# A change to a kernel

A Trainium2 kernel in Tile for eight cores. Each change is traced through the code before it is run; then its result is given, and at the end why.

## The inputs

From the reference program:

~~~python
kernel_name = 'mk_adj_resnorm_d2_adj_512_10e2f9'
_drawn_inputs = setup_float32
def setup_float32(seed: int = 0):
    np.random.seed(seed)
    _w = jnp.asarray
    def _rec_inputs():
        import jax
        import jax.numpy as jnp
        _gk = jax.random.key(0)
        x = -0.0005207 + 1.001 * jax.random.normal(jax.random.fold_in(_gk, 1), (16, 1024, 512), jnp.float32)
        _w = (1.0 + jnp.arange(1024, dtype=jnp.float32)) ** -0.5
        _w = _w / _w.mean()
        _pij = jnp.clip(0.015625 * _w[:, None] * _w[None, :], 0.0, 1.0)
        _a = jax.random.uniform(jax.random.fold_in(_gk, 2), (16, 1024, 1024)) < _pij
        _a = jnp.logical_or(_a, jnp.eye(1024, dtype=bool))
        _af = _a.astype(jnp.float32)
        adj = _af
        return x, adj
    x, adj = _rec_inputs()
    def _L0_gnn_setup():
        import jax, jax.numpy as jnp
        import numpy as np
        N = 4096
        F_IN = 512
        UNITS = 64
        HEADS = 8
        NEG_BIG = -10000000000.0
        key = jax.random.key(0)
        ks = jax.random.split(key, 7)
        X = jax.random.normal(ks[0], (1, N, F_IN), dtype=jnp.float32)
        A = (jax.random.uniform(ks[1], (1, N, N)) < 0.008).astype(jnp.float32)
        A = jnp.maximum(A, jnp.eye(N, dtype=jnp.float32)[None])
        glorot = lambda k, shp: jax.random.uniform(k, shp, jnp.float32, -1.0, 1.0) * jnp.sqrt(6.0 / (shp[-2] + shp[-1]))
        W = glorot(ks[2], (HEADS, F_IN, UNITS))
        b = jnp.zeros((HEADS, UNITS), dtype=jnp.float32)
        a_self = glorot(ks[3], (HEADS, UNITS, 1))[..., 0]
        a_neigh = glorot(ks[4], (HEADS, UNITS, 1))[..., 0]
        return {'X': X, 'A': A, 'W': W, 'b': b, 'a_self': a_self, 'a_neigh': a_neigh}
    _L0_gnn_all = _L0_gnn_setup()
    _L0_gnn_in = {k: v for k, v in _L0_gnn_all.items() if k in ('W', 'b', 'a_self', 'a_neigh', )}
    del _L0_gnn_all
    def _L1_gnn_setup():
        import jax, jax.numpy as jnp
        import numpy as np
        EPS = 1e-06
        key = jax.random.key(0)
        k1, k2, k3 = jax.random.split(key, 3)
        B, N, F, O = (8, 4096, 512, 512)
        x = jax.random.normal(k1, (B, N, F), dtype=jnp.float32)
        adj = jax.random.uniform(k2, (B, N, N), dtype=jnp.float32)
        W = jax.random.normal(k3, (O, 2 * F), dtype=jnp.float32) * (1.0 / np.sqrt(2 * F))
        return {'x': x, 'adj': adj, 'W': W}
    _L1_gnn_all = _L1_gnn_setup()
    _L1_gnn_in = {k: v for k, v in _L1_gnn_all.items() if k in ('W', )}
    del _L1_gnn_all
    return {
        "x": x,
        "adj": adj,
        "L0_gnn_W": _L0_gnn_in["W"],
        "L0_gnn_b": _L0_gnn_in["b"],
        "L0_gnn_a_self": _L0_gnn_in["a_self"],
        "L0_gnn_a_neigh": _L0_gnn_in["a_neigh"],
        "L1_gnn_W": _L1_gnn_in["W"],
    }
def setup_float32(seed=0):
    import zlib
    import numpy as np
    out = dict(_drawn_inputs(seed))
    spreads = {'L0_gnn_b': (0.0, 0.1)}
    factors = {}
    for name, (base, spread) in spreads.items():
        noise = np.random.default_rng([zlib.crc32(name.encode()), seed]).standard_normal(out[name].shape)
        drawn = base * np.exp(spread * noise) if base else spread * noise
        out[name] = jnp.asarray(drawn.astype(out[name].dtype))
    for name, factor in factors.items():
        out[name] = (out[name] * factor).astype(out[name].dtype)
    return out
def setup_inputs():
    return {k: jnp.asarray(v).astype(jnp.bfloat16) for k, v in setup_float32(0).items()}
~~~

## The kernel

This version passes the check below.

~~~python
from concourse import mybir, bass
from concourse.libnrt import PhysicalAddress, get_dma_mask_from_physical, logical_to_physical_core_id
from concourse.masks import make_identity
bf16 = mybir.dt.bfloat16
f32 = mybir.dt.float32
ALU = mybir.AluOpType
AF = mybir.ActivationFunctionType
ENG = mybir.EngineType
N, F, H, U = 1024, 512, 8, 64
NT, KT = N // 128, F // 128
NG = 2
TYPES = {0: "DMDMDMDM", 1: "DMDMDMDM"}
POOL = {"D": (0,), "M": (0, 1)}
ORDER = {"D": (1, 2, 3, 0), "M": (2, 3, 0, 1)}
TBUFS = {"D": 5, "M": 7}
BOUND = 50.0
def heads_of(g, kinds):
    return [h for h in range(H) if TYPES[g][h] in kinds]
def merge(main, side, start=0.0, end=1.0):
    n, m = len(main), len(side)
    k = 0
    for i, c in enumerate(main):
        c()
        due = m if end <= start else int(m * min(1.0, max(0.0, ((i + 1) / n - start) / (end - start))) + 1e-9)
        while k < due:
            side[k]()
            k += 1
    while k < m:
        side[k]()
        k += 1
def input_shard_spec():
    c = ("core_a", "core_b", "hbm")
    return {"x": (c, None, None), "adj": (c, None, None)}
def order_after(tc, later, earlier):
    tc.add_manual_dep(later.ins, earlier.ins.name,
                      mybir.DependencyInfo(mybir.DependencyClass.NoSync, mybir.DependencyReason.DATA),
                      reason="first matmul of the bank clears it")
def kernel(tc, ins, outs):
    nc = tc.nc
    x_d, adj_d, out = ins["x"], ins["adj"], outs[0]
    W0_d, b_d, as_d, an_d, W1_d = (ins["L0_gnn_W"], ins["L0_gnn_b"], ins["L0_gnn_a_self"], ins["L0_gnn_a_neigh"],
                                   ins["L1_gnn_W"])
    V, S, G, T_ = nc.vector, nc.scalar, nc.gpsimd, nc.tensor
    recv = nc.dram_tensor("recv", [7, NG * NT, 128, F], bf16)
    r_dram = nc.dram_tensor("r_rows", [NG, H, N], bf16)
    n_dram = nc.dram_tensor("n_rows", [NG, H, N], f32)
    with (
        tc.sbuf_pool(name="const", bufs=1) as cp,
        tc.sbuf_pool(name="big", bufs=1) as bp,
        tc.sbuf_pool(name="work", bufs=2) as wp,
        tc.sbuf_pool(name="small", bufs=4) as sp,
        tc.psum_pool(name="pg", bufs=4) as pg,
        tc.psum_pool(name="po", bufs=4) as po,
    ):
        ident = cp.tile([128, 128], bf16, name="ident")
        make_identity(nc, ident[:])
        ones = cp.tile([128, 128], bf16, name="ones")
        G.memset(ones[:], 1.0)
        eps_t = cp.tile([128, 1], f32, name="eps")
        G.memset(eps_t[:], 1e-5)
        brow = cp.tile([1, H * U], bf16, name="brow")
        a_s = cp.tile([128, 4], bf16, name="a_s")
        a_n = cp.tile([128, 4], bf16, name="a_n")
        ablk = cp.tile([128, 72], bf16, name="ablk")
        W0 = cp.tile([128, KT, H, U], bf16, name="W0")
        x_t = [bp.tile([128, NT, F], bf16, name="x%d" % g) for g in range(NG)]
        def load_x(g, eng):
            for q in range(2):
                eng.dma_start(out=x_t[g][:, 4 * q:4 * q + 4, :],
                              in_=x_d[g, 512 * q:512 * q + 512, :].rearrange("(t p) f -> p t f", p=128))
        a_nat = {}
        def load_a(g, eng):
            for ib in range(NT):
                a_nat[g, ib] = wp.tile([128, N], bf16, name="anat", bufs=10)
                eng.dma_start(out=a_nat[g, ib][:], in_=adj_d[g, ib * 128:ib * 128 + 128, :])
        for kt in range(KT):
            nc.sync.dma_start(out=W0[:, kt, :, :],
                                in_=W0_d[:, kt * 128:kt * 128 + 128, :].rearrange("h p u -> p h u"))
        nc.gpsimd.dma_start(out=a_s[:], in_=as_d[:, :].rearrange("(a b) u -> (b u) a", b=2))
        nc.gpsimd.dma_start(out=a_n[:], in_=an_d[:, :].rearrange("(a b) u -> (b u) a", b=2))
        nc.gpsimd.dma_start(out=brow[:], in_=b_d[:, :].rearrange("(o h) u -> o (h u)", o=1))
        load_x(0, nc.sync)
        load_x(1, nc.sync)
        load_a(0, nc.sync)
        W1n = [wp.tile([128, 2, 2 * F], bf16, name="TD", bufs=5) for _ in range(2)]
        for q in range(2):
            nc.sync.dma_start(out=W1n[q][:],
                              in_=W1_d[256 * q:256 * q + 256, :].rearrange("(t p) f -> p t f", p=128))
        G.memset(ablk[:], 0.0)
        for b in range(2):
            G.tensor_copy(out=ablk[64 * b:64 * b + 64, b:b + 55:18], in_=a_s[64 * b:64 * b + 64, :])
            G.tensor_copy(out=ablk[64 * b:64 * b + 64, 8 + b:8 + b + 55:18], in_=a_n[64 * b:64 * b + 64, :])
        Wa = cp.tile([128, KT, 16], bf16, name="Wa")
        Wl = cp.tile([128, KT, 16], bf16, name="Wl")
        def make_wa():
            W0T = wp.tile([128, 4, F], bf16, name="TD", bufs=5)
            for hp in range(4):
                ps = pg.tile([128, F], bf16, name="g")
                for kt in range(KT):
                    T_.transpose(ps[:, kt * 128:kt * 128 + 128], W0[:, kt, 2 * hp:2 * hp + 2, :], ident[:])
                (S.copy if hp % 2 else V.tensor_copy)(out=W0T[:, hp, :], in_=ps[:])
            ps = pg.tile([128, KT, 16], f32, name="g")
            first = None
            for kt in range(KT):
                for hp in range(4):
                    mm = T_.matmul(ps[:, kt, :], lhsT=W0T[:, hp, kt * 128:kt * 128 + 128],
                                   rhs=ablk[:, 16 * hp:16 * hp + 16], start=first is None, stop=kt == 3 and hp == 3)
                    if first is not None:
                        order_after(tc, mm, first)
                    first = mm
            V.tensor_copy(out=Wa[:], in_=ps[:])
            V.tensor_tensor(out=Wl[:], in0=ps[:], in1=Wa[:], op=ALU.subtract)
        xT, w_, iw_, vv_, r_, AT, fv, R_ = {}, {}, {}, {}, {}, {}, {}, {}
        top = cp.tile([128, NG], f32, name="top")
        def x_transpose(g):
            xT[g] = bp.tile([128, KT, N], bf16, name="xT", bufs=2)
            for q in range(4):
                ps = pg.tile([128, KT, 256], bf16, name="g")
                for it in range(2):
                    for kt in range(KT):
                        T_.transpose(ps[:, kt, it * 128:it * 128 + 128],
                                     x_t[g][:, 2 * q + it, kt * 128:kt * 128 + 128], ident[:])
                (S.copy if q % 2 else V.tensor_copy)(out=xT[g][:, :, 256 * q:256 * q + 256], in_=ps[:])
        def scalars(g):
            ps = pg.tile([128, NT, 16], f32, name="g")
            prev = None
            for it in range(NT):
                for kt in range(KT):
                    mm = T_.matmul(ps[:, it, :], lhsT=xT[g][:, kt, it * 128:it * 128 + 128], rhs=Wa[:, kt, :],
                                   start=prev is None, stop=it == NT - 1 and kt == KT - 1)
                    if prev is not None:
                        order_after(tc, mm, prev)
                    prev = mm
            V.tensor_reduce(out=top[:, g:g + 1], in_=ps[:], axis=mybir.AxisListType.XY, op=ALU.max,
                            apply_absolute_value=True)
            sc = cp.tile([128, NT, 16], f32, name="sc%d" % g)
            V.tensor_scalar(out=sc[:], in0=ps[:], scalar1=BOUND, scalar2=-BOUND, op0=ALU.min, op1=ALU.max)
            r_[g] = cp.tile([128, NT, H], bf16, name="r%d" % g)
            w_[g] = cp.tile([128, NT, H], f32, name="w%d" % g)
            iw_[g] = cp.tile([128, NT, H], f32, name="iw%d" % g)
            vv_[g] = cp.tile([128, NT, H], f32, name="vv%d" % g)
            S.activation(out=r_[g][:], in_=sc[:, :, 0:8], func=AF.Exp, scale=-0.8)
            S.activation(out=w_[g][:], in_=sc[:, :, 8:16], func=AF.Exp, scale=0.8)
            S.activation(out=iw_[g][:], in_=sc[:, :, 8:16], func=AF.Exp, scale=-0.8)
            S.activation(out=vv_[g][:], in_=sc[:, :, 8:16], func=AF.Exp, scale=0.2)
            for h in range(H):
                pass
            V.tensor_tensor(out=vv_[g][:, :, 1:8:2], in0=vv_[g][:, :, 1:8:2], in1=w_[g][:, :, 1:8:2], op=ALU.mult)
        def r_rows(g):
            rr = wp.tile([H, N], bf16, name="rr", bufs=1)
            ps = pg.tile([H, N], bf16, name="g")
            for it in range(NT):
                T_.transpose(ps[:, it * 128:it * 128 + 128], r_[g][:, it, :], ident[:])
            S.copy(out=rr[:], in_=ps[:])
            nc.sync.dma_start(out=r_dram[g], in_=rr[:])
        def load_r(g):
            for h in range(H):
                if TYPES[g][h] != "P":
                    R_[g, h] = wp.tile([128, N], bf16, name="R", bufs=8)
                    nc.sync.dma_start(out=R_[g, h][:], in_=r_dram[g, h:h + 1, :].broadcast_to([128, N]))
        def exact_attention(g):
            sn = cp.tile([128, NT, 16], f32, name="sn")
            fh = cp.tile([128, NT, U], bf16, name="fh")
            with tc.For_i(0, NT, 1) as it:
                ps = pg.tile([128, 16], f32, name="g")
                for kt in range(KT):
                    for Wp in (Wa, Wl):
                        T_.matmul(ps[:], lhsT=xT[g][:, kt, bass.ds(it * 128, 128)], rhs=Wp[:, kt, :],
                                  start=kt == 0 and Wp is Wa, stop=kt == KT - 1 and Wp is Wl)
                V.tensor_copy(out=sn[:, bass.ds(it, 1), :], in_=ps[:].unsqueeze(1))
            for h in range(H):
                nc.sync.dma_start(out=n_dram[g, h].rearrange("(t p) -> p t", p=128), in_=sn[:, :, 8 + h])
            with tc.For_i(0, H, 1) as h:
                with tc.For_i(0, NT, 1) as jt:
                    ps = pg.tile([128, U], f32, name="g")
                    T_.matmul(ps[:], lhsT=ones[0:1, :], rhs=brow[:, bass.ds(h * U, U)], start=True, stop=False)
                    for kt in range(KT):
                        T_.matmul(ps[:], lhsT=xT[g][:, kt, bass.ds(jt * 128, 128)], rhs=W0[:, kt, bass.ds(h, 1), :],
                                  start=False, stop=kt == KT - 1)
                    V.tensor_copy(out=fh[:, bass.ds(jt, 1), :], in_=ps[:].unsqueeze(1))
                nb = wp.tile([128, N], f32, name="TM", bufs=7)
                nc.sync.dma_start(out=nb[:], in_=n_dram[g, bass.ds(h, 1), :].broadcast_to([128, N]))
                with tc.For_i(0, NT, 1) as it:
                    am = wp.tile([128, N], bf16, name="TM", bufs=7)
                    nc.sync.dma_start(out=am[:], in_=adj_d[g, bass.ds(it * 128, 128), :])
                    e = wp.tile([128, N], f32, name="TM", bufs=7)
                    mk = wp.tile([128, N], f32, name="TM", bufs=7)
                    p = wp.tile([128, N], bf16, name="diag")
                    pT = wp.tile([128, NT, 128], bf16, name="diag")
                    one = sp.tile([128, 4], f32, name="one")
                    V.tensor_copy(out=one[:, 0:1].unsqueeze(2), in_=sn[:, bass.ds(it, 1), bass.ds(h, 1)])
                    S.activation(out=e[:], in_=nb[:], func=AF.Identity, bias=one[:, 0:1])
                    V.scalar_tensor_tensor(out=e[:], in0=e[:], scalar=0.2, in1=e[:], op0=ALU.mult, op1=ALU.max)
                    V.tensor_scalar(out=mk[:], in0=am[:], scalar1=1e10, scalar2=-1e10, op0=ALU.mult, op1=ALU.add)
                    V.tensor_tensor(out=e[:], in0=e[:], in1=mk[:], op=ALU.add)
                    V.tensor_reduce(out=one[:, 1:2], in_=e[:], axis=mybir.AxisListType.X, op=ALU.max, negate=True)
                    S.activation(out=p[:], in_=e[:], func=AF.Exp, bias=one[:, 1:2], accum_out=one[:, 2:3])
                    V.reciprocal(out=one[:, 3:4], in_=one[:, 2:3])
                    ps = pg.tile([128, NT, 128], bf16, name="g")
                    for jt in range(NT):
                        T_.transpose(ps[:, jt, :], p[:, jt * 128:jt * 128 + 128], ident[:])
                    V.tensor_copy(out=pT[:], in_=ps[:])
                    ps = pg.tile([128, U], f32, name="g")
                    for jt in range(NT):
                        T_.matmul(ps[:], lhsT=pT[:, jt, :], rhs=fh[:, jt, :], start=jt == 0, stop=jt == NT - 1)
                    hb = sp.tile([128, 1, U], bf16, name="hx", bufs=1)
                    V.tensor_scalar(out=hb[:, 0, :], in0=ps[:], scalar1=one[:, 3:4], scalar2=0.0, op0=ALU.mult,
                                    op1=ALU.max)
                    xs = x_t[g][:, bass.ds(it, 1), bass.ds(h * U, U)]
                    V.tensor_tensor(out=xs, in0=xs, in1=hb[:], op=ALU.add)
        cnt = cp.tile([1, 1], mybir.dt.int32, name="cnt")
        def count_bad():
            bad = cp.tile([128, NG], bf16, name="bad")
            V.tensor_scalar(out=bad[:], in0=top[:], scalar1=BOUND, scalar2=None, op0=ALU.is_gt)
            ps = pg.tile([1, NG], f32, name="g")
            T_.matmul(ps[:], lhsT=ones[:, 0:1], rhs=bad[:], start=True, stop=True)
            tot = cp.tile([1, 1], f32, name="tot")
            V.tensor_reduce(out=tot[:], in_=ps[:], axis=mybir.AxisListType.X, op=ALU.add)
            V.tensor_copy(out=cnt[:], in_=tot[:])
        def guard():
            val = nc.values_load(cnt[0:1, 0:1], min_val=0, max_val=128 * NG)
            with tc.If(val > 0):
                for g in range(NG):
                    exact_attention(g)
                for g in range(NG):
                    V.memset(xT[g][:], 0.0)
                V.memset(brow[:], 0.0)
                V.memset(fv[0][:, :, :, 0:U], 0.0)
        def at_chunks(g):
            AT[g] = bp.tile([128, NT, N], bf16, name="AT%d" % g)
            def tr(ib):
                ps = pg.tile([128, NT, 128], bf16, name="g")
                for jt in range(NT):
                    T_.transpose(ps[:, jt, :], a_nat[g, ib][:, jt * 128:jt * 128 + 128], ident[:])
                (V.tensor_copy if g == 0 and ib % 2 else S.copy)(out=AT[g][:, :, ib * 128:ib * 128 + 128], in_=ps[:])
            return [lambda ib=ib: tr(ib) for ib in range(NT)]
        def feat_chunks(g):
            fv[g] = bp.tile([128, NT, H, U + 1], bf16, name="fv", bufs=2)
            def one(jt):
                V.tensor_copy(out=fv[g][:, jt, :, U:U + 1], in_=vv_[g][:, jt, :].unsqueeze(2))
                ps = pg.tile([128, H, U], f32, name="g")
                T_.matmul(ps[:], lhsT=ones[0:1, :], rhs=brow[:], start=True, stop=False)
                for kt in range(KT):
                    T_.matmul(ps[:], lhsT=xT[g][:, kt, jt * 128:jt * 128 + 128], rhs=W0[:, kt, :, :], start=False,
                              stop=kt == KT - 1)
                V.tensor_tensor(out=fv[g][:, jt, :, 0:U], in0=ps[:],
                                in1=vv_[g][:, jt, :].unsqueeze(2).broadcast_to([128, H, U]), op=ALU.mult)
            return [lambda jt=jt: one(jt) for jt in range(NT)]
        rdeg, deg, uT = {}, {}, {}
        def head_chunks(g, h):
            kind = TYPES[g][h]
            st = {}
            def acc(it, lhsT, rhs, stop):
                b = it // 4
                mm = T_.matmul(st["O"][b][:, it % 4, 0:rhs.shape[-1]], lhsT=lhsT, rhs=rhs, start=b not in st,
                               stop=stop and it % 4 == 3)
                if b in st:
                    order_after(tc, mm, st[b])
                st[b] = mm
            st["T"] = {}
            def make(q):
                Tt = st["T"][q] = wp.tile([128, 2, N], bf16, name="T" + kind, bufs=TBUFS[kind])
                for e in range(2):
                    jt = 2 * q + e
                    if kind == "M":
                        S.activation(out=Tt[:, e, :], in_=R_[g, h][:], func=AF.Relu, bias=-1.0,
                                     scale=iw_[g][:, jt, h:h + 1])
                    else:
                        V.tensor_scalar(out=Tt[:, e, :], in0=R_[g, h][:], scalar1=w_[g][:, jt, h:h + 1],
                                        scalar2=None, op0=ALU.max)
                eng = G if q in POOL[kind] else V
                eng.tensor_tensor(out=Tt[:], in0=Tt[:], in1=AT[g][:, 2 * q:2 * q + 2, :], op=ALU.mult)
            def use(n):
                q = ORDER[kind][n]
                if n == 0:
                    st["O"] = [po.tile([128, 4, U + 1], f32, name="O") for _ in range(2)]
                Tt = st["T"].pop(q)
                for e in range(2):
                    jt = 2 * q + e
                    for it in range(NT):
                        sl = slice(it * 128, it * 128 + 128)
                        if kind != "D":
                            acc(it, AT[g][:, jt, sl], fv[g][:, jt, h, :], False)
                        acc(it, Tt[:, e, sl], fv[g][:, jt, h, :], n == 3 and e == 1)
                if n == 3:
                    O = st["O"]
                    rec = sp.tile([128, NT], f32, name="rec")
                    hb = sp.tile([128, NT, U], bf16, name="hb", bufs=2)
                    for b in range(2):
                        bs = slice(4 * b, 4 * b + 4)
                        V.reciprocal(out=rec[:, bs].unsqueeze(2), in_=O[b][:, :, 64:65])
                        V.scalar_tensor_tensor(out=hb[:, bs, :], in0=O[b][:, :, 0:64], scalar=0.0,
                                               in1=rec[:, bs].unsqueeze(2).broadcast_to([128, 4, U]),
                                               op0=ALU.max, op1=ALU.mult)
                        xs = x_t[g][:, bs, h * U:h * U + U]
                        V.tensor_tensor(out=xs, in0=xs, in1=hb[:, bs, :], op=ALU.add)
            return [lambda q=q: make(q) for q in range(4)], [lambda n=n: use(n) for n in range(4)]
        def degrees(g):
            deg[g] = cp.tile([128, NT], f32, name="deg%d" % g)
            rdeg[g] = cp.tile([128, NT], f32, name="rdeg%d" % g)
            ps = pg.tile([128, NT], f32, name="g")
            prev = None
            for it in range(NT):
                for jt in range(NT):
                    mm = T_.matmul(ps[:, it:it + 1], lhsT=AT[g][:, jt, it * 128:it * 128 + 128], rhs=ones[:, 0:1],
                                   start=prev is None, stop=it == NT - 1 and jt == NT - 1)
                    if prev is not None:
                        order_after(tc, mm, prev)
                    prev = mm
            V.tensor_scalar(out=deg[g][:], in0=ps[:], scalar1=1e-6, scalar2=None, op0=ALU.max)
            V.reciprocal(out=rdeg[g][:], in_=deg[g][:])
        def u_transpose(g, kt):
            if kt == 0:
                uT[g] = bp.tile([128, KT, N], bf16, name="xT", bufs=2)
            ps = pg.tile([128, N], bf16, name="g")
            for it in range(NT):
                T_.transpose(ps[:, it * 128:it * 128 + 128], x_t[g][:, it, kt * 128:kt * 128 + 128], ident[:])
            S.copy(out=uT[g][:, kt, :], in_=ps[:])
        def att_chunks():
            heads = [[head_chunks(g, h) for h in (2 * k, 2 * k + 1)] for g in range(NG) for k in range(KT)]
            chunks = [[], []]
            chunks[0] = list(heads[0][1][0])
            chunks[0].insert(2, heads[0][0][0][0])
            late = None
            for n, (D, M) in enumerate(heads):
                g = n // KT
                for q in range(4):
                    if q < 3:
                        chunks[g].append(D[0][q + 1])
                    elif n + 1 < len(heads):
                        chunks[g].append(heads[n + 1][0][0][0])
                    if n + 1 < len(heads):
                        chunks[g].append(heads[n + 1][1][0][q])
                    chunks[g].append(D[1][q])
                    chunks[g].append(M[1][q])
                    if q == 1 and late:
                        chunks[g].append(late)
                        late = None
                late = lambda g=g, kt=n % KT: u_transpose(g, kt)
                if n % KT == KT - 1:
                    chunks[g].append(late)
                    late = None
            return chunks
        W1T = cp.tile([128, 8, F], bf16, name="W1T")
        def centre_w1():
            sums = cp.tile([128, 8], f32, name="w1s")
            junk = sp.tile([128, F], bf16, name="tt", bufs=3)
            for q in range(2):
                for t in range(2):
                    for hf in range(2):
                        c = 4 * q + 2 * t + hf
                        S.activation(out=junk[:], in_=W1n[q][:, t, hf * F:hf * F + F], func=AF.Copy,
                                     accum_out=sums[:, c:c + 1])
            V.tensor_scalar(out=sums[:], in0=sums[:], scalar1=1.0 / F, scalar2=None, op0=ALU.mult)
            for q in range(2):
                for t in range(2):
                    for hf in range(2):
                        c = 4 * q + 2 * t + hf
                        wsl = W1n[q][:, t, hf * F:hf * F + F]
                        V.tensor_scalar(out=wsl, in0=wsl, scalar1=sums[:, c:c + 1], scalar2=None, op0=ALU.subtract)
        def w1_transpose(q):
            for kt in (2 * q, 2 * q + 1):
                ps = pg.tile([128, F], bf16, name="g")
                for ob in range(4):
                    T_.transpose(ps[:, ob * 128:ob * 128 + 128], W1n[ob // 2][:, ob % 2, kt * 128:kt * 128 + 128], ident[:])
                S.copy(out=W1T[:, kt, :], in_=ps[:])
        def layer1_chunks(g, ot):
            st = {"t1": {}}
            def stats(b):
                if b == 0:
                    st["mv"] = sp.tile([128, NT, 2], f32, name="mv0", bufs=1)
                    for n in ("rs", "sd", "dr", "q", "e1"):
                        st[n] = sp.tile([128, NT], f32, name=n + "0", bufs=1)
                mv = st["mv"]
                bs = slice(4 * b, 4 * b + 4)
                for it in range(4 * b, 4 * b + 4):
                    bt = sp.tile([128, 6], f32, name="st")
                    V.bn_stats(out=bt[:], in_=x_t[g][:, it, :])
                    V.bn_aggr(out=mv[:, it, :], in_=bt[:])
                sd, rs, dr, q, e1 = (st[n][:, bs] for n in ("sd", "rs", "dr", "q", "e1"))
                S.activation(out=sd.unsqueeze(2), in_=mv[:, bs, 1:2], func=AF.Sqrt, bias=eps_t[:])
                V.reciprocal(out=rs, in_=sd)
                V.tensor_tensor(out=dr, in0=deg[g][:, bs], in1=rs, op=ALU.mult)
                V.tensor_tensor(out=q, in0=rdeg[g][:, bs], in1=sd, op=ALU.mult)
                V.tensor_scalar(out=e1.unsqueeze(2), in0=mv[:, bs, 1:2], scalar1=1e-5, scalar2=1e-5, op0=ALU.add,
                                op1=ALU.mult)
                if b == 1:
                    st["y"] = bp.tile([128, NT, F], bf16, name="fv", bufs=2)
            def proj(t, off):
                ps = pg.tile([128, F], f32, name="g")
                for kt in range(KT):
                    T_.matmul(ps[:], lhsT=uT[g][:, kt, t * 128:t * 128 + 128], rhs=W1T[:, off + kt, :],
                              start=kt == 0, stop=kt == KT - 1)
                return ps
            def ymm(jt):
                S.activation(out=st["y"][:, jt, :], in_=proj(jt, KT)[:], func=AF.Copy, scale=st["rs"][:, jt:jt + 1])
            def z1mm(it):
                st["t1"][it] = sp.tile([128, F], bf16, name="t1", bufs=4)
                S.activation(out=st["t1"][it][:], in_=proj(it, 0)[:], func=AF.Copy, scale=st["dr"][:, it:it + 1])
            def zmm(it):
                sl = slice(it * 128, it * 128 + 128)
                ps = pg.tile([128, F], f32, name="g")
                T_.matmul(ps[:], lhsT=ident[:], rhs=st["t1"][it][:], start=True, stop=False)
                for jt in range(NT):
                    T_.matmul(ps[:], lhsT=AT[g][:, jt, sl], rhs=st["y"][:, jt, :], start=False, stop=jt == NT - 1)
                tt = sp.tile([128, F], bf16, name="tt", bufs=3)
                S.activation(out=tt[:], in_=ps[:], func=AF.Relu, scale=st["q"][:, it:it + 1])
                V.tensor_tensor(out=tt[:], in0=tt[:], in1=x_t[g][:, it, :], op=ALU.add)
                bt = sp.tile([128, 6], f32, name="st")
                mv = sp.tile([128, 2], f32, name="mv1")
                V.bn_stats(out=bt[:], in_=tt[:])
                V.bn_aggr(out=mv[:], in_=bt[:])
                rs = sp.tile([128, 1], f32, name="rs1")
                S.activation(out=rs[:], in_=mv[:, 1:2], func=AF.Sqrt, bias=st["e1"][:, it:it + 1])
                V.reciprocal(out=rs[:], in_=rs[:])
                V.tensor_scalar(out=ot[it][:, :], in0=tt[:], scalar1=mv[:, 0:1], scalar2=rs[:], op0=ALU.subtract,
                                op1=ALU.mult)
            z1 = [lambda t=t: z1mm(t) for t in range(NT)]
            z2 = [lambda t=t: zmm(t) for t in range(NT)]
            mixed = z1[:4] + [c for t in range(4) for c in (z2[t], z1[t + 4])] + z2[4:]
            return [lambda: stats(0), lambda: stats(1)] + [lambda t=t: ymm(t) for t in range(NT)] + mixed
        ot = {0: [wp.tile([128, F], bf16, name="ot%d" % i, bufs=1) for i in range(NT)]}
        at0 = at_chunks(0)
        with tc.manual_schedule(engines={ENG.PE, ENG.Activation, ENG.DVE}):
            warm = wp.tile([128, F], bf16, name="rr", bufs=1)
            V.memset(warm[:], 0.0)
            ps = pg.tile([128, F], f32, name="g")
            for _ in range(11):
                T_.matmul(ps[:], lhsT=warm[:, 0:128], rhs=warm[:], start=True, stop=True)
            make_wa()
            x_transpose(0)
            scalars(0)
            f0 = feat_chunks(0)
            f0[0]()
            r_rows(0)
            f0[1]()
            x_transpose(1)
            scalars(1)
            f0[2]()
            r_rows(1)
            count_bad()
            for c in f0[3:4] + at0[:4]:
                c()
        tc.no_sync_barrier()
        guard()
        load_r(0)
        for c in f0[4:5] + at0[4:6] + f0[5:6] + at0[6:] + f0[6:] + [centre_w1]:
            c()
        load_a(1, nc.sync)
        load_r(1)
        att = att_chunks()
        merge(att[0], feat_chunks(1) + [lambda: degrees(0)] + [lambda q=q: w1_transpose(q) for q in range(4)]
              + at_chunks(1) + [lambda: degrees(1)], 0.0, 0.7)
        merge(att[1], layer1_chunks(0, ot[0]), 0.0, 0.75)
        ot1 = [wp.tile([128, 4, F], bf16, name="TD", bufs=5) for _ in range(2)]
        ot[1] = [ot1[i // 4][:, i % 4, :] for i in range(NT)]
        for c in layer1_chunks(1, ot[1]):
            c()
        send(tc, nc, out, recv, ot)
def send(tc, nc, out, recv, ot):
    npc = NG * NT
    tiles = [ot[g][t] for g in range(NG) for t in range(NT)]
    with tc.collective(replica_groups=[list(range(8))], shared_outs=[recv[:, :, :, :]], sems=npc // 2) as cc:
        for arm in tc.SwitchCoreId([ENG.Pool, ENG.SP], n=256):
            r = arm.logical % 8
            base = arm.logical - r
            me = int(arm) % 128
            dst = logical_to_physical_core_id(base, arm.node_id_4, trn_type="TRN2")
            if r:
                pa = PhysicalAddress.from_phys(dst, node_id=arm.node_id_4)
                mask = get_dma_mask_from_physical(me, dst)
                for i in range(npc):
                    cc.remote_dma(recv[r - 1, i], tiles[i][:, :], remote_sem=cc.sems[i // 2], pid=pa.pnc,
                                  routing_id=pa.rid, dma_engine_mask=mask)
            else:
                cc.wait_entry_barrier(synchronizes=[recv[:, :, :, :]])
                n = 0
                for k in range(1, 8):
                    src = logical_to_physical_core_id(base + k, arm.node_id_4, trn_type="TRN2")
                    n += bin(get_dma_mask_from_physical(src, dst)).count("1")
                for i in range(0, npc, 2):
                    for t in (i, i + 1):
                        nc.sync.dma_start(out=out[t // 8, (t % 8) * 128:(t % 8) * 128 + 128, :], in_=tiles[t][:, :])
                    cc.wait_inc(cc.sems[i // 2], 2 * n, acquire=[recv[:, i:i + 2]])
                    for t in (i, i + 1):
                        nc.sync.dma_start(out=out[2 + t // 8:16:2, (t % 8) * 128:(t % 8) * 128 + 128, :],
                                          in_=recv[:, t])
~~~

## The check

Each version is built for the chip and then run in the instruction-level simulator with its race detector on. The run must end, and the outputs must be finite and agree with the reference within bounds. A version can fail by a data race, a semaphore race, a deadlock, NaN or inf, wrong values, a read of memory that it has not written, or a refusal by the build. The simulator fills memory that was never written with NaN and refuses most reads of bytes that still belong to an earlier tile. Tile gives a tile its slot at its first write; tiles of one tag take their slots in the order in which the code first writes them, while other ready work may be reordered; a deadlock over slots is found when the kernel is built. The race detector takes semaphore waits and drains, with what follows from them, as order. Queue order serves between TensorE's matmuls and transposes, except in the row-tile case below; on another engine it does not order a compute instruction's write after an earlier compute instruction's read, whatever the distance. It also counts as data races, when nothing orders them, two engines on one PSUM bank and 32-partition quadrant, reads included; two matmuls from different row tiles of one tiling mode into one bank and quadrant; and two Pool instructions in which different Q7 cores both read or both write the same 16 partitions, the cores being counted from each operand's start partition. A wait on an engine's compute instruction covers its earlier compute instructions. Most reads of SBUF or PSUM bytes last written under another tensor's name are refused, padding included.

## Change 1, to the kernel above

~~~diff
--- before.py
+++ after.py
@@ -80,12 +80,13 @@
         nc.gpsimd.dma_start(out=a_n[:], in_=an_d[:, :].rearrange("(a b) u -> (b u) a", b=2))
         nc.gpsimd.dma_start(out=brow[:], in_=b_d[:, :].rearrange("(o h) u -> o (h u)", o=1))
         load_x(0, nc.sync)
+        load_a(0, nc.sync)
         load_x(1, nc.sync)
-        load_a(0, nc.sync)
-        W1n = [wp.tile([128, 2, 2 * F], bf16, name="TD", bufs=5) for _ in range(2)]
-        for q in range(2):
-            nc.sync.dma_start(out=W1n[q][:],
-                              in_=W1_d[256 * q:256 * q + 256, :].rearrange("(t p) f -> p t f", p=128))
+        W1n = []
+        def load_w1():
+            for ob in range(4):
+                W1n.append(wp.tile([128, 2 * F], bf16, name="anat", bufs=10))
+                nc.sync.dma_start(out=W1n[ob][:], in_=W1_d[128 * ob:128 * ob + 128, :])
         G.memset(ablk[:], 0.0)
         for b in range(2):
             G.tensor_copy(out=ablk[64 * b:64 * b + 64, b:b + 55:18], in_=a_s[64 * b:64 * b + 64, :])
@@ -183,18 +184,18 @@
                 with tc.For_i(0, NT, 1) as it:
                     am = wp.tile([128, N], bf16, name="TM", bufs=7)
                     nc.sync.dma_start(out=am[:], in_=adj_d[g, bass.ds(it * 128, 128), :])
-                    e = wp.tile([128, N], f32, name="TM", bufs=7)
-                    mk = wp.tile([128, N], f32, name="TM", bufs=7)
+                    both = bp.tile([128, 2, N], f32, name="fv", bufs=2)
+                    e, mk = both[:, 0, :], both[:, 1, :]
                     p = wp.tile([128, N], bf16, name="diag")
                     pT = wp.tile([128, NT, 128], bf16, name="diag")
                     one = sp.tile([128, 4], f32, name="one")
                     V.tensor_copy(out=one[:, 0:1].unsqueeze(2), in_=sn[:, bass.ds(it, 1), bass.ds(h, 1)])
-                    S.activation(out=e[:], in_=nb[:], func=AF.Identity, bias=one[:, 0:1])
-                    V.scalar_tensor_tensor(out=e[:], in0=e[:], scalar=0.2, in1=e[:], op0=ALU.mult, op1=ALU.max)
-                    V.tensor_scalar(out=mk[:], in0=am[:], scalar1=1e10, scalar2=-1e10, op0=ALU.mult, op1=ALU.add)
-                    V.tensor_tensor(out=e[:], in0=e[:], in1=mk[:], op=ALU.add)
-                    V.tensor_reduce(out=one[:, 1:2], in_=e[:], axis=mybir.AxisListType.X, op=ALU.max, negate=True)
-                    S.activation(out=p[:], in_=e[:], func=AF.Exp, bias=one[:, 1:2], accum_out=one[:, 2:3])
+                    S.activation(out=e, in_=nb[:], func=AF.Identity, bias=one[:, 0:1])
+                    V.scalar_tensor_tensor(out=e, in0=e, scalar=0.2, in1=e, op0=ALU.mult, op1=ALU.max)
+                    V.tensor_scalar(out=mk, in0=am[:], scalar1=1e10, scalar2=-1e10, op0=ALU.mult, op1=ALU.add)
+                    V.tensor_tensor(out=e, in0=e, in1=mk, op=ALU.add)
+                    V.tensor_reduce(out=one[:, 1:2], in_=e, axis=mybir.AxisListType.X, op=ALU.max, negate=True)
+                    S.activation(out=p[:], in_=e, func=AF.Exp, bias=one[:, 1:2], accum_out=one[:, 2:3])
                     V.reciprocal(out=one[:, 3:4], in_=one[:, 2:3])
                     ps = pg.tile([128, NT, 128], bf16, name="g")
                     for jt in range(NT):
@@ -319,15 +320,14 @@
         def att_chunks():
             heads = [[head_chunks(g, h) for h in (2 * k, 2 * k + 1)] for g in range(NG) for k in range(KT)]
             chunks = [[], []]
-            chunks[0] = list(heads[0][1][0])
-            chunks[0].insert(2, heads[0][0][0][0])
+            first = [c for q in range(4) for c in (heads[0][1][0][q], heads[0][0][0][q])]
             late = None
             for n, (D, M) in enumerate(heads):
                 g = n // KT
                 for q in range(4):
-                    if q < 3:
+                    if q < 3 and n:
                         chunks[g].append(D[0][q + 1])
-                    elif n + 1 < len(heads):
+                    elif q == 3 and n + 1 < len(heads):
                         chunks[g].append(heads[n + 1][0][0][0])
                     if n + 1 < len(heads):
                         chunks[g].append(heads[n + 1][1][0][q])
@@ -340,7 +340,7 @@
                 if n % KT == KT - 1:
                     chunks[g].append(late)
                     late = None
-            return chunks
+            return first, chunks
         W1T = cp.tile([128, 8, F], bf16, name="W1T")
         def centre_w1():
             sums = cp.tile([128, 8], f32, name="w1s")
@@ -349,20 +349,20 @@
                 for t in range(2):
                     for hf in range(2):
                         c = 4 * q + 2 * t + hf
-                        S.activation(out=junk[:], in_=W1n[q][:, t, hf * F:hf * F + F], func=AF.Copy,
+                        S.activation(out=junk[:], in_=W1n[2 * q + t][:, hf * F:hf * F + F], func=AF.Copy,
                                      accum_out=sums[:, c:c + 1])
             V.tensor_scalar(out=sums[:], in0=sums[:], scalar1=1.0 / F, scalar2=None, op0=ALU.mult)
             for q in range(2):
                 for t in range(2):
                     for hf in range(2):
                         c = 4 * q + 2 * t + hf
-                        wsl = W1n[q][:, t, hf * F:hf * F + F]
+                        wsl = W1n[2 * q + t][:, hf * F:hf * F + F]
                         V.tensor_scalar(out=wsl, in0=wsl, scalar1=sums[:, c:c + 1], scalar2=None, op0=ALU.subtract)
         def w1_transpose(q):
             for kt in (2 * q, 2 * q + 1):
                 ps = pg.tile([128, F], bf16, name="g")
                 for ob in range(4):
-                    T_.transpose(ps[:, ob * 128:ob * 128 + 128], W1n[ob // 2][:, ob % 2, kt * 128:kt * 128 + 128], ident[:])
+                    T_.transpose(ps[:, ob * 128:ob * 128 + 128], W1n[ob][:, kt * 128:kt * 128 + 128], ident[:])
                 S.copy(out=W1T[:, kt, :], in_=ps[:])
         def layer1_chunks(g, ot):
             st = {"t1": {}}
@@ -431,24 +431,34 @@
             x_transpose(0)
             scalars(0)
             f0 = feat_chunks(0)
+            r_rows(0)
+            load_r(0)
             f0[0]()
-            r_rows(0)
+            for c in at0:
+                c()
+            first, att = att_chunks()
+            first[0]()
             f0[1]()
+            first[1]()
+            f0[2]()
+            first[2]()
             x_transpose(1)
+            first[3]()
+            f0[3]()
             scalars(1)
-            f0[2]()
+            first[4]()
             r_rows(1)
+            first[5]()
+            f0[4]()
             count_bad()
-            for c in f0[3:4] + at0[:4]:
+            for c in (first[6], f0[5], first[7], f0[6], f0[7]):
                 c()
         tc.no_sync_barrier()
         guard()
-        load_r(0)
-        for c in f0[4:5] + at0[4:6] + f0[5:6] + at0[6:] + f0[6:] + [centre_w1]:
-            c()
+        load_w1()
+        centre_w1()
         load_a(1, nc.sync)
         load_r(1)
-        att = att_chunks()
         merge(att[0], feat_chunks(1) + [lambda: degrees(0)] + [lambda q=q: w1_transpose(q) for q in range(4)]
               + at_chunks(1) + [lambda: degrees(1)], 0.0, 0.7)
         merge(att[1], layer1_chunks(0, ot[0]), 0.0, 0.75)
~~~

### Trace

1. The hunks in order.
 - Loads: `load_a(0)` moves before `load_x(1)` on SP. W1 leaves tag `TD` for four `[128, 2F]` tiles of tag `anat`, loaded by a deferred `load_w1()`.
 - `exact_attention`: `e` and `mk` leave tag `TM` for one f32 tile `both` of tag `fv`, bufs 2.
 - `att_chunks`: returns `first`, the eight makes of heads 0 and 1 of graph 0. The loop drops D makes for n = 0.
 - `centre_w1`, `w1_transpose`: indices become `W1n[2*q+t]` and `W1n[ob]`.
 - Manual block: `load_r(0)`, all of `at0`, all of `f0` and `first` now run before the guard. After it come `load_w1`, `centre_w1`, `load_a(1)`, `load_r(1)`.

2. Is W1 indexed alike? Before, tile q, sub-row t held rows 256q+128t+p. Now tile ob holds rows 128·ob+p, so ob = 2q+t. q=0,t=0 gives 0; q=1,t=1 gives 3. In the transpose, `W1n[ob//2][:, ob%2, ...]` becomes `W1n[ob]`. The list is filled by `load_w1()` before `centre_w1()` indexes it, so no name is empty. The bytes match.

3. Do the `anat` slots suffice? Size is 2048 bytes per partition for both kinds, so no growth. `load_a(0)` takes 8 of 10, and they are released by the eight `tr(ib)` in the manual block. Then W1 takes 4 and `load_a(1)` wants 8, which makes 12. The last two, `a_nat[1,6]` and `a_nat[1,7]`, need a release. W1n tiles are released after `w1_transpose(3)`; `a_nat[1,0]` after `tr(0)` of graph 1. Side order in the merge is 8 feats, degrees, 4 w1 transposes, 8 `at` chunks, degrees, so both releases precede `tr(6)`.

4. Could the two blocked loads hold up something that those releases need? After them in the code, also on SP, comes `load_r(1)`. Its R tiles are read by graph 1 makes. Chunk counts of `att[0]`: n=0 gives 3+3+3+4 = 13, n=1 and n=2 give 17 each, n=3 gives 18, total 65. The side work ends at 0.7·65 = 45.5, and the first graph 1 make lies in n=3, from index 47. The w1 transposes need PE, a `g` bank, ACT and the earlier `centre_w1`. No cycle. R itself has 8 slots: the `R_[1,h]` wait for slots of the `R_[0,h]`, the last of which is read by the makes during n=2.

5. Are the makes all present exactly once, before use? `first` = M0,D0,M1,D1,M2,D2,M3,D3 of heads 1 and 0. In the loop at n=0, q=0..2 append no D make (`q < 3 and n`), and q=3 appends heads[1] D make 0. At n=1, q=0..2 append D makes 1..3. At n=7 nothing is made. D use order is 1,2,3,0: for n=1, use 0 takes T[1], made just before it. M use order is 2,3,0,1, all made during the preceding head. Each `st["T"].pop(q)` finds its key.

6. `TD` and `TM` slots. `TD`: W0T takes one and is released after `make_wa`; four D tiles follow, at most 5 of 5. At n=0, q=3, three are popped before the next D make 0, so 2 are live. `TM`: four are live before the loop; make, use, make, use keeps at most 5 of 7. Across the guard four `TM` stay live and three are free: `nb` and `am` take two; for g=1 the next `nb` and `am` use the third and a released one. With `e` and `mk` still in `TM` this would have been 8 against 7; their move resolves it.

7. Does `both` find a slot of `fv`? Its size is 2·1024·4 = 8192 bytes against 8·8·65·2 = 8320, so the tag does not grow. `fv[0]` holds one slot through the guard, as `V.memset(fv[0]...)` and every graph 0 use read or write it later. `both` for g=0 takes the other. Does `both` for g=1 then insist on `fv[0]`'s slot? Allocation is from freed slots rather than strict rotation, so the slot released by the first `both` serves. `fv[1]` is first written after the guard, by code order, and waits for that release. `y` of graph 0 needs `fv[0]` to end, which follows the last graph 0 use. This holds.

8. Guard semantics. All `f0` now precede the guard, so `fv[0]` is fully written; the memset zeroes its features and leaves the column `U`. `feat_chunks(1)` still reads zeroed `xT[1]` and `brow`. `exact_attention` reads `xT`, `W0`, `brow`, `x_t` and `adj_d`, none altered by the hoisted makes. With these inputs the branch is not expected: Wa spread is about 8·0.059·0.175 = 0.083, scores about 22.6·0.083 = 1.9, far below `BOUND`.

9. Who writes what the hoisted makes read? `R_[0,h]` comes from `load_r(0)`, which follows `r_rows(0)`; that DMA writes `r_dram[0]` and Tile places the wait on its completion semaphore. The Trainium skill says that two DMAs on one queue are not ordered except by that wait; the dependence through `r_dram` is tracked by access, as it already is for `load_r(1)`. `iw_[0]` and `w_[0]` come from `scalars(0)`, `AT[0]` from `at0`, which ends before `first[0]`. `a_nat` is loaded earlier on SP. Nothing is read unwritten.

10. Deadlock in the fixed order of PE, ACT, DVE? `first[0]` on ACT waits for R, which waits for the copy of `rr`, an earlier ACT instruction, and for the PE transposes before it. `at0` waits for DMAs and for `g` banks. `x_transpose(1)` waits for `x1`, queued on SP before `r_rows(0)`. `rr` has one buffer: `r_rows(1)` waits for the store of graph 0 only. Pool runs q=0 of D and q=0,1 of M; each waits on earlier ACT or DVE work, and nothing in the block waits on Pool. PSUM tag `g` with 4 banks is drained in the same order it fills. No backward edge appears.

11. Legality of new operands: Pool multiplies SBUF tiles only; `e` and `mk` are plain `[128, N]` f32 slices at offsets 0 and 4096 bytes. `count_bad` still follows `scalars(0)` and `scalars(1)`, so both columns of `top` are written. `first` in `make_wa` is local there, so the kernel's name does not collide.

12. Weighing: no fault is found. The riskiest access is `both` in tag `fv` beside live `fv[0]`; `fv` has `bufs=2`, and the second slot is free at the guard, reused by g=1 and only later by `fv[1]`. Next is the 12-against-10 demand on `anat`, released by `w1_transpose(3)` ahead of graph 1's `tr` chunks. The forecast is that the version should pass, with a remaining risk of a build-time slot deadlock.

Verdict before the run: it passes the check (chance of passing: 82 in 100).

### Result

The version deadlocked.

~~~text
concourse.bass_interp.DeadlockException: Deadlock detected!
Tile TM_710 (needed by I-646, BassTileConditionalBlock from kernel.py::223) is waiting for a slot of tag 'TM' (without tag= or offset=, a tile's tag is its name) of pool 'work' (bufs=7); only 4 of that tag's slots are held (by TM_437, TM_461, TM_563, TM_598), but this control-flow block can't start until as many are free as its body uses.
Tile TD_1218 (needed by I-1219, InstTensorScalarPtr from kernel.py::270) is waiting for a slot of tag 'TD' (without tag= or offset=, a tile's tag is its name) of pool 'work' (bufs=5); all of that tag's slots are held by TD_1130, TD_449, TD_506, TD_579, TD_610.
Tile anat_916 (needed by I-917, InstDMACopy from kernel.py::75) is waiting for a slot of tag 'anat' (without tag= or offset=, a tile's tag is its name) of pool 'work' (bufs=10); all of that tag's slots are held by anat_877, anat_879, anat_881, anat_883, anat_904, anat_906, anat_908, anat_910, anat_912, anat_914.
Tile R_924 (needed by I-925, InstDMACopy from kernel.py::161) is waiting for a slot of tag 'R' (without tag= or offset=, a tile's tag is its name) of pool 'work' (bufs=8); all of that tag's slots are held by R_337, R_339, R_341, R_343, R_345, R_347, R_920, R_922.
If the tiles on a line above must be live at the same time, raise bufs= for their tag or give some of them another tag.
Core 0, ins I-919, InstDMACopy from kernel.py::75 deadlocked waiting for instruction I-917, InstDMACopy from kernel.py::75 to start in instruction I-919
Core 0, ins I-927, InstDMACopy from kernel.py::161 deadlocked waiting for instruction I-925, InstDMACopy from kernel.py::161 to start in instruction I-927
Core 0, ins I-929, InstDMACopy from kernel.py::161 deadlocked waiting for instruction I-927, InstDMACopy from kernel.py::161 to start in instruction I-929
Core 0, ins I-939, InstActivation from kernel.py::267 deadlocked waiting for instruction I-711, InstDMACopy from kernel.py::183 to start in instruction I-939
[cut]
~~~

## Trying a fix

Block I-646, the guard's `tc.If`, needs slots of tag `TM` for TM_710, the `nb` written by the DMA of line 183. The hoisted `first` has made M0 to M3 of head 1: TM_437, TM_461, TM_563 and TM_598, whose uses follow the guard. Three of seven slots are free. The body traces `nb` and `am` for each of two graphs, four tiles, and likely claims them all (at most bufs) at entry; reuse inside it does not count. The TD_1218, anat_916 and R_924 lines likely follow from the blocked guard; the message is cut. The body must claim at most three `TM`. Creating `nb`, `am` and `both` once for both graphs supplies that and keeps the early makes.

~~~diff
--- before.py
+++ after.py
@@ -160,5 +160,5 @@
                     R_[g, h] = wp.tile([128, N], bf16, name="R", bufs=8)
                     nc.sync.dma_start(out=R_[g, h][:], in_=r_dram[g, h:h + 1, :].broadcast_to([128, N]))
-        def exact_attention(g):
+        def exact_attention(g, nb, am, both):
             sn = cp.tile([128, NT, 16], f32, name="sn")
             fh = cp.tile([128, NT, U], bf16, name="fh")
@@ -180,10 +180,7 @@
                                   start=False, stop=kt == KT - 1)
                     V.tensor_copy(out=fh[:, bass.ds(jt, 1), :], in_=ps[:].unsqueeze(1))
-                nb = wp.tile([128, N], f32, name="TM", bufs=7)
                 nc.sync.dma_start(out=nb[:], in_=n_dram[g, bass.ds(h, 1), :].broadcast_to([128, N]))
                 with tc.For_i(0, NT, 1) as it:
-                    am = wp.tile([128, N], bf16, name="TM", bufs=7)
                     nc.sync.dma_start(out=am[:], in_=adj_d[g, bass.ds(it * 128, 128), :])
-                    both = bp.tile([128, 2, N], f32, name="fv", bufs=2)
                     e, mk = both[:, 0, :], both[:, 1, :]
                     p = wp.tile([128, N], bf16, name="diag")
@@ -222,6 +219,9 @@
             val = nc.values_load(cnt[0:1, 0:1], min_val=0, max_val=128 * NG)
             with tc.If(val > 0):
+                nb = wp.tile([128, N], f32, name="TM", bufs=7)
+                am = wp.tile([128, N], bf16, name="TM", bufs=7)
+                both = bp.tile([128, 2, N], f32, name="fv", bufs=2)
                 for g in range(NG):
-                    exact_attention(g)
+                    exact_attention(g, nb, am, both)
                 for g in range(NG):
                     V.memset(xT[g][:], 0.0)
~~~

The guard now brings two `TM` tiles against three free slots and one `fv` tile against one, so it can start with `first` in place. Tag sizes stay as they were. The shared tiles are rewritten across loops and graphs, which Tile orders by access, as `sn` and `fh` already span loops. The remaining risk is a deadlock that this one hid, around `anat` or `R` on SP, or a tile that lives across sibling loops. A pass is likelier than not. Chance of passing: 77 in 100.

The patched version passed the check.

The run confirms that `TM` demand at the guard was the fault and that sharing the tiles cures it; the patched version was not run on a chip. The early makes stay; each graph's own buffers are given up. No message line names `fv`. That the body claims all four `TM` tiles is borne out: three slots were free and the block was still refused, so its count was above three, and the body names only four.

## Why change 1 failed

The rule comes from the message, as it puts it here for tag `TM`: this control-flow block can't start until as many slots "are free as its body uses". In change 1 the body names four `TM` tiles, `nb` and `am` for each graph, and three slots were free. The refusal means that the count was above three, so a slot that one tile of the body could hand to the next is not deducted. The passing kernel named eight `TM` tiles in the body against seven slots, so the count cannot exceed `bufs`. There the makes followed the guard, so no M tile held a slot while the block waited.

On a chip. The build stops while the instructions are being ordered, so no program exists and nothing reaches a chip.

The trace in hindsight. Step 6 went wrong: "for g=1 the next `nb` and `am` use the third and a released one". It let the branch take slots one at a time, without asking whether the body's whole demand must be free before it starts. The refusal with three slots free shows that such reuse is not deducted, so the move of `e` and `mk` did not resolve the shortage as the step says. Step 7 rests on the same reuse for `fv`: "the slot released by the first `both` serves". The message does not report a shortage there.

Step 10 found "No backward edge" by looking only inside the manual block; the edge runs from the guard to the uses behind it. Step 12 then ranked `fv` and `anat` as the risks and left `TM` out. The demand of 12 against 10 on `anat` is real, but the patched version passes with it unchanged, so that wait was a consequence. The counts in steps 4 and 7 (65 chunks, 8192 against 8320 bytes) hold.

Three smaller statements are false, without bearing on the failure. Step 4 ends the reads of graph 0's R tiles at n=2, but D makes 1 to 3 of head 6 read `R_[0,6]` during n=3. Step 5 says that nothing is made at n=7, but `if q < 3 and n` appends D makes 1 to 3 there as well. Step 10 says that nothing in the block waits on Pool, but `make_wa` reads `ablk` and the feature matmuls read `ones`, both written by Pool beforehand.

To carry over. When work is hoisted ahead of a Tile `If`, count for each tag whose held tiles the body does not use (as `TM` here) the slots still held across it and compare the rest with all the tiles that the body draws from that tag, up to `bufs` and without deducting reuse inside the body, since the message says the block starts only when as many are free as its body uses. Check that the holders' releases do not stand behind the block.
